# A change to a kernel

A Trainium2 kernel in raw Bass. Each change is traced through the code before it is run; then its result is given, and at the end why.

## The inputs

From the reference program:

~~~python
kernel_name = 'mk_cond_seq_d4_seqx_r8_e497c7'
~~~

The reference program's inputs, by name, type and shape:

~~~text
x: float32 [4, 256, 128]
cond_1024: float32 [4, 128]
mask_BxSxSx11_ik0: int32 [4, 256, 256, 11]
L0_cond_W_mod: float32 [128, 768]
L0_cond_b_mod: float32 [768]
L0_cond_W_qkv: float32 [128, 3072]
L0_cond_W_out: float32 [1024, 128]
L0_cond_b_out: float32 [128]
L0_cond_W1: float32 [128, 512]
L0_cond_b1: float32 [512]
L0_cond_W2: float32 [512, 128]
L0_cond_b2: float32 [128]
L1_cond_W_self: float32 [128, 256]
L1_cond_b_self: float32 [128]
L1_cond_w_bias: float32 [11]
L1_cond_b_bias: float32 []
L1_cond_Wq: float32 [2, 128, 128]
L1_cond_bq: float32 [2, 128]
L1_cond_Wk: float32 [2, 128, 128]
L1_cond_bk: float32 [2, 128]
L1_cond_Wout: float32 [2, 16, 8, 128]
L1_cond_bout: float32 [2, 128]
L2_cond_ln_g: float32 [128]
L2_cond_ln_b: float32 [128]
L2_cond_Wg: float32 [128, 128]
L2_cond_bg: float32 [128]
L2_cond_Wb: float32 [128, 128]
L2_cond_bb: float32 [128]
L2_cond_Wqkv: float32 [384, 128]
L2_cond_bqkv: float32 [384]
L2_cond_Wp: float32 [128, 128]
L2_cond_bp: float32 [128]
L2_cond_W1: float32 [512, 128]
L2_cond_b1: float32 [512]
L2_cond_W2: float32 [128, 512]
L2_cond_b2: float32 [128]
L3_cond_Wqkv: float32 [128, 384]
L3_cond_Wproj: float32 [128, 128]
L3_cond_bproj: float32 [128]
L3_cond_W1: float32 [128, 512]
L3_cond_b1: float32 [512]
L3_cond_W2: float32 [512, 128]
L3_cond_b2: float32 [128]
L3_cond_g1: float32 [128]
L3_cond_be1: float32 [128]
L3_cond_g2: float32 [128]
L3_cond_be2: float32 [128]
L3_cond_Wada: float32 [128, 768]
L3_cond_bada: float32 [768]
~~~

## The kernel

This version passes the check below. Parts that the changes do not touch are left out, as marked.

~~~python
import math
from contextlib import ExitStack
import concourse.bass as bass
from concourse import mybir
ALU = mybir.AluOpType
ACT = mybir.ActivationFunctionType
AX_X = mybir.AxisListType.X
F32 = mybir.dt.float32
BF16 = mybir.dt.bfloat16
I32 = mybir.dt.int32
B, T, D = 4, 256, 128
ROOMS = 2
# ... lines 13 to 15 left out
DH0 = 64
DH = D // H
FF = 512
FC = FF // 128
NG, NL = 20, 11
NEG = -9000000000000000.0
MASKED = -1.0e30
EPS = 1e-5
# ... lines 24 to 30 left out
    at, out = 0, {}
# ... lines 32 to 35 left out
W0_AT, W0_N = columns(W0_COLS)
# ... lines 37 to 39 left out
VEC_AT, VEC_N = columns(VEC_COLS)
(SC0A, SH0A, G0A, GB0A, SC0B, SH0B, G0B, GB0B, SC2, SH2, G2, GB2,
 SC3A, SH3A, G3A, GB3A, SC3B, SH3B, G3B, GB3B) = range(20)
MODS = 20
GH = 4
# ... lines 45 to 51 left out
W_PARTS = 4
# ... lines 53 to 56 left out
EXP_LN_SET = "natural_log_exp_and_others"
# ... lines 58 to 83 left out
FM_TICK = 6
# ... lines 85 to 105 left out
def schedule():
    order, ticks, ended = [], {}, {}
    step = 0
    def tick(phase):
# ... lines 110 to 203 left out
MLPS = [p for p in LIGHT_ORDER if p[0] == "mlp"]
# ... lines 205 to 243 left out
        for _ in range(FM_TICK):
# ... lines 245 to 255 left out
        for _ in range(Y_TICK):
# ... lines 257 to 264 left out
        for tick in range(L1_TICKS):
# ... lines 266 to 274 left out
        for _ in range(3):
# ... lines 276 to 284 left out
def cond_seq_kernel(nc, x_t, adj, w0, wqk0, w1, w2, w3, wp2, wproj3, vecs, rows, out_t):
    with ExitStack() as ctx:
        def sb(name, shape, dt=F32):
            return ctx.enter_context(nc.sbuf_tensor(name, shape, dt))
        def sem(name):
            return ctx.enter_context(nc.semaphore(name))
        w0s = sb("w0s", [128, W0_N])
        w1s = sb("w1s", [128, W1_N])
        w2s = sb("w2s", [128, W2_N])
        w3s = sb("w3s", [128, W3_N])
        wpad = {2: sb("wp2s", [128, 4, D]), 3: sb("wproj3s", [128, 4, D])}
        vec = sb("vec", [128, VEC_N])
        bv2 = sb("bv2", [128, D])
        wbias = sb("wbias", [128, NL + 1])
        ident = sb("ident", [128, 128])
        identb = sb("identb", [128, 128], BF16)
        ones = sb("ones", [128, 64])
        eps = sb("eps", [128, 1])
        lnd = sb("lnd", [128, 1])
        zero = sb("zero", [128, 1])
# ... lines 305 to 309 left out
        silu = sb("silu", [128, 3, B])
        raw = sb("raw", [128, 14, B])
        mods_all = sb("mods_all", [128, MODS, B])
        qw_all = sb("qw_all", [1, B, D])
        bq1s = sb("bq1s", [128, 2])
        bout1 = sb("bout1", [128, 1])
        xT = sb("xT", [128, B, T])
# ... lines 317 to 323 left out
        room = sb("room", [128, ROOMS, NT * H * DH0])
        wqk0s = room[:, 0, :].rearrange("p (h n) -> p h n", h=H)
# ... lines 326 to 332 left out
        adj_s = sb("adj_s", [128, ROOMS, 2, NT, NG * NL], I32)
# ... lines 334 to 341 left out
        vbd = room5[:, 0:2 * D].rearrange("p (d c n) -> p d c n", d=2, c=4)
        wT = sb("wT", [128, 2, 4 * D])
# ... lines 344 to 353 left out
        adj_w = room4[:, 0:2 * NT * NG * NL].rearrange("p (d i l) -> p d i l", d=2, l=NL)
# ... lines 355 to 362 left out
        asum = sb("asum", [128, L1_UNITS, H])
        arec = sb("arec", [128, L1_UNITS, H])
        wgt = sb("wgt", [128, 2, H, 32])
# ... lines 366 to 372 stand in the diff
        wbias_in = sem("wbias_in")
        x_loaded = [sem(f"x_loaded{b}") for b in range(B)]
        pads_zero = sem("pads_zero")
        consts = sem("consts")
        consts_step = sem("consts_step")
        more_step = sem("more_step")
        more_consts = sem("more_consts")
        act_exp_c = sem("act_exp_c")
# ... lines 381 to 460 stand in the diff
        adj_loaded = [sem(f"adj_loaded{b}") for b in range(B)]
        stats_ready = sem("stats_ready")
# ... lines 463 to 481 left out
        part_in_dram = [sem(f"part{p}_in_dram") for p in range(PARTS)]
# ... lines 483 to 520 left out
        def bank(key):
            return psum[:, W_BANK + W_BANK_OF[key], :]
# ... lines 523 to 530 left out
        def s_bank(*key):
            return psum[:, S_BANK + S_BANK_OF[key], :]
        def wait_s_bank_free(pe, *key):
            at = S_PLAN.index(key)
            if at >= 2:
                kind, n, *b = S_PLAN[at - 2]
                if kind == "W":
                    pe.wait_ge((w_by_act, w_by_dve)[n % 2], n // 2 + 1)
                    return
                reader, of_batch = {"s": (max_done, 0), "mT": (mT_ready, 0), "G": (g_ready, H // 2),
                                    "V by act": (v_by_act, NT), "V by dve": (v_by_dve, NT)}[kind]
                pe.wait_ge(reader, n + 1 + (of_batch * b[0] if b else 0))
        def w_heads(n):
            return wqk0t[:, :, 4 * DH0 * n:4 * DH0 * (n + 1)].rearrange("p s (h d) -> p s h d", d=DH0)
        def mod(i, b):
            return mods_all[:, i, b:b + 1]
# ... lines 547 to 552 stand in the diff
                    for n in range(NT):
                        nodes = slice(n * 128, (n + 1) * 128)
                        sp.dma_start(adj_s[:, b % ROOMS, 0, n, :].rearrange("p (m l) -> p m l", l=NL),
                                     adj[b, nodes, 0:NG, :]).then_inc(adj_loaded[b], 16)
                        sp.dma_start(adj_s[:, b % ROOMS, 1, n, :].rearrange("p (m l) -> p m l", l=NL),
                                     adj[b, 0:NG, nodes, :].rearrange("m p l -> p m l")).then_inc(adj_loaded[b], 16)
                sp.wait_ge(pads_zero, 2)
                for src, dst in ((wp2, wpad[2]), (wproj3, wpad[3])):
                    by_j = src.rearrange("(g j d) n -> j d g n", g=4, j=4)
                    for j in range(4):
                        sp.dma_start(dst[32 * j:32 * j + DH, :, :], by_j[j]).then_inc(pads_in, 16)
                for a, (_, layer, b) in enumerate(QKVS):
                    r = b % ROOMS
                    if a >= ROOMS:
                        for half in range(2):
                            sp.wait_ge(stack_ready[r][half], 16 * 2 * PARTS * (a // ROOMS))
                    for p in range(PARTS):
                        sp.wait_ge((part1_ready, part2_ready, part3_ready)[p], (2, 1, 1)[p] * (a + 1))
                        for s in range(2):
                            sp.dma_start(scratch[r, s, p].rearrange("d (h t) -> h d t", h=H), parts[:, r, p, s]
                                         ).then_inc(part_in_dram[p], 16)
                    for half in range(2):
                        heads, at = slice(half * H // 2, (half + 1) * H // 2), half * H * T // 2
                        if a < ROOMS:
                            sp.wait_ge(stack_zero, 4 * a + 2)
                        else:
                            sp.wait_ge(st_full, U_BASE[ATTENTIONS[B + a - ROOMS]] + (half + 1) * H // 2)
                        for p in range(PARTS):
                            sp.wait_ge(part_in_dram[p], 16 * 2 * (a + 1))
                            copies = scratch[r, 0, p, :, at:at + H * T // 2].unsqueeze(0).broadcast_to([PARTS, DH, H * T // 2])
                            sp.dma_start(stacks[COPIES * p:COPIES * (p + 1), r, 0, heads].rearrange("c h t -> c (h t)"), copies
                                         ).then_inc(stack_ready[r][half], 16)
                        if a < ROOMS:
                            sp.wait_ge(stack_zero, 4 * a + 4)
                        for o in range(PARTS):
                            sp.dma_start(stacks[COPIES * o:COPIES * (o + 1), r, 1, heads].rearrange("c h t -> c (h t)"),
                                         scratch[r, 1, :, :, at:at + H * T // 2].rearrange("p d n -> (p d) n")
                                         ).then_inc(stack_ready[r][half], 16)
                for b in range(B):
                    sp.wait_ge(x_ready, x_after("mlp", 3, b))
                    sp.dma_start(out_t[b], xT[:, b, :]).then_inc(out_stored, 16)
# ... lines 594 to 599 stand in the diff
                    for i in range(STEPS):
                        yield
                        if 0 <= i - ST_LAG < H and layer == 0:
# ... lines 603 to 606 left out
                            nc.gpsimd.tensor_tensor(pairsum[:, u % SUM_RING, :], pt[:, pt_slot(u), 0:T],
                                                    pt[:, pt_slot(u), T:2 * T], ALU.add
# ... lines 609 to 611 left out
                        if g is not None and layer != 0:
# ... lines 613 to 616 left out
                            nc.gpsimd.tensor_copy(stacks[SHIFT_ROW:128, b % ROOMS, 0, GH * g:GH * (g + 1), :],
                                                  mT[SHIFT_ROW:128, at % 2, :].unsqueeze(1).broadcast_to(
# ... lines 619 to 621 left out
                        if layer == 0 and b >= B - ROOMS and half is not None:
# ... lines 623 to 631 left out
                            if half == 1:
                                by_half = sel[SHIFT_ROW:128].unsqueeze(2).broadcast_to([128 - SHIFT_ROW, GH, NT, 128])
# ... lines 634 to 640 left out
                def layer1(b):
                    first = L1_UNITS * b
                    for _ in range(L1_START):
                        yield
                    for tick in range(L1_TICKS):
                        i = tick - L1_MASK
                        if 0 <= i < L1_UNITS:
# ... lines 648 to 651 left out
                            bias = bias1[:, b, d, t * NG:(t + 1) * NG].unsqueeze(1).broadcast_to([128, H, NG])
                            nc.gpsimd.tensor_tensor(aff[:, i], aff[:, i], bias, ALU.add).then_inc(aff_biased, 1)
                            latest[aff_biased] = first + i + 1
                        w = tick - L1_MAX
                        if 0 <= w < L1_UNITS:
                            pool.wait_ge(amax_ready, first + w + 1)
                            pool.wait_ge(aff_biased, first + w + 1)
                            nc.gpsimd.tensor_tensor(aff[:, w], aff[:, w],
                                                    amax[:, w, :].unsqueeze(2).broadcast_to([128, H, NG]),
                                                    ALU.subtract).then_inc(aff_shifted, 1)
                            latest[aff_shifted] = first + w + 1
                        if tick in L1_WEIGHTS:
                            w = L1_WEIGHTS.index(tick)
# ... lines 665 to 667 left out
                            nc.gpsimd.tensor_tensor(wgt[:, w % 2, :, 0:NG], aff[:, w],
                                                    arec[:, w, :].unsqueeze(2).broadcast_to([128, H, NG]),
                                                    ALU.mult).then_inc(wgt_ready, 1)
                            latest[wgt_ready] = first + w + 1
                        yield
                def norm(name, b):
                    for _ in range(3):
                        yield
                    gb = {"0a": GB0A, "0b": GB0B, "2a": GB2, "2b": SH2, "3a": GB3A, "3b": GB3B}[name]
                    updates = x_before(("norm", name, b))
                    if updates:
# ... lines 679 to 684 stand in the diff
                    a = QKVS.index(("qkv", layer, b))
                    for _ in range(4):
                        yield
# ... lines 688 to 694 left out
                done = [0]
                def step(ins):
                    done[0] += 1
                    ins.then_inc(more_step, 1)
                    pool.wait_ge(more_step, done[0])
                step(nc.gpsimd.memset(sel[:], 0.0))
                for at in (0, GH, DH0, DH0 + GH, SHIFT_ROW, SHIFT_ROW + GH):
                    step(nc.gpsimd.affine_select(out=sel[:], in_=sel[:], compare_op=ALU.not_equal, fill=1.0, base=-at,
                                                 pattern=[[-1, GH], [0, 128]], channel_multiplier=1))
                step(nc.gpsimd.memset(mask_qk[:], 0.0))
                step(nc.gpsimd.memset(mask_kq[:], 0.0))
                step(nc.gpsimd.affine_select(out=mask_qk[:], in_=mask_qk[:], compare_op=ALU.is_ge, fill=MASKED, base=0,
                                             pattern=[[-1, 128]], channel_multiplier=1))
                step(nc.gpsimd.affine_select(out=mask_kq[:], in_=mask_kq[:], compare_op=ALU.is_ge, fill=MASKED, base=0,
                                             pattern=[[1, 128]], channel_multiplier=-1))
                step(nc.gpsimd.memset(mask1[:], 1.0))
                step(nc.gpsimd.affine_select(out=mask1[:], in_=mask1[:], compare_op=ALU.is_ge, fill=0.0, base=0,
                                             pattern=[[-DH, H], [0, NG]], channel_multiplier=1))
                step(nc.gpsimd.affine_select(out=mask1[:], in_=mask1[:], compare_op=ALU.is_ge, fill=0.0, base=DH - 1,
                                             pattern=[[DH, H], [0, NG]], channel_multiplier=-1))
                by_head = mask2[:, :].rearrange("p (h g) -> p h g", g=DH)
                step(nc.gpsimd.memset(mask2[:], 1.0))
                step(nc.gpsimd.affine_select(out=by_head, in_=by_head, compare_op=ALU.is_ge, fill=0.0, base=0,
                                             pattern=[[-32, 4], [0, DH]], channel_multiplier=1))
                step(nc.gpsimd.affine_select(out=by_head, in_=by_head, compare_op=ALU.is_ge, fill=0.0, base=31,
                                             pattern=[[32, 4], [0, DH]], channel_multiplier=-1))
# ... lines 721 to 723 left out
                nc.gpsimd.memset(wgt[:], 0.0).then_inc(more_consts, 1)
                nc.gpsimd.memset(wpad[2][:], 0.0).then_inc(pads_zero, 1)
                nc.gpsimd.memset(wpad[3][:], 0.0).then_inc(pads_zero, 1)
# ... lines 727 to 732 stand in the diff
                    yield
                    act.wait_ge(mv_ready, NT * (n + 1))
                    nc.scalar.activation(lnv[:], mv[:, :, 1], ACT.Ln, bias=eps[:, 0:1]
                                         ).then_inc(lnv_ready, 1)
                    act.wait_ge(lnv_ready, n + 1)
# ... lines 738 to 757 stand in the diff
                        nc.scalar.copy(qk0b[:, b % ROOMS, n], qk0[:, b % ROOMS, n]).then_inc(gb_ready, 1)
                    for t in range(NT):
                        if b >= ROOMS:
                            act.wait_ge(pt_used, U_BASE[0, b - ROOMS] + H)
                        act.wait_ge(v_full, 2 * (NT * b + t) + 1)
                        nc.scalar.copy(v0[:, b % ROOMS, t, 0:512], s_bank("V by act", t, b)).then_inc(v_by_act, 1)
                        yield
                        yield
                def attention(layer, b):
                    width = NT * T if layer != 3 else T + 128
                    for i in range(STEPS):
                        yield
                        g = mT_step(layer, i)
                        if g is not None:
                            at = G_BASE[layer, b] + g
                            act.wait_ge(mT_full, at + 1)
                            rows = s_bank("mT", at)[:, 0:T // 2].bitcast(BF16)
                            if layer == 0:
                                nc.scalar.copy(mT[:, at % 2, :], rows).then_inc(mT_ready, 1)
                            else:
                                if at - 2 >= FIRST_LATE_G:
                                    act.wait_ge(mT_spread, at - 2 - FIRST_LATE_G + 1)
                                nc.scalar.copy(mT[SHIFT_ROW:128, at % 2, :], rows[SHIFT_ROW:128]).then_inc(mT_ready, 1)
                        if 0 <= i - ST_LAG < H:
# ... lines 782 to 787 left out
                            nc.scalar.activation(pt[:, pt_slot(u), 0:width], psum[:, ST_BANK + u % 2, 0:width],
                                                 ACT.Exp, scale=EXP_SCALE[layer]).then_inc(pt_ready, 1)
                        o = o_at(layer, i)
                        if o is not None:
                            o += O_BASE[layer, b]
                            if layer == 0:
# ... lines 794 to 796 left out
                                sums = psum[:, O_BANK + o % 2, T:2 * T]
# ... lines 798 to 802 left out
                            nc.scalar.activation(rden[:, o % 2, :], rden[:, o % 2, :], ACT.Exp, scale=-1.0,
                                                 bias=(lnd if layer == 2 else zero)[:, 0:1]).then_inc(rden_ready, 1)
                        yield
                def mlp(layer, b):
                    yield
                    nc.scalar.preload_act_table_set(GELU_SET)
                    for c in range(FC):
                        key = ("ff", layer, c // 2, b)
                        wait_full(act, key)
                        done = FC * MLPS.index(("mlp", layer, b)) + c + 1
                        nc.scalar.activation(ff[:, c, :], bank(key)[:, (c % 2) * T:(c % 2 + 1) * T], ACT.Gelu,
                                             bias=col(0, "b1_0" if layer == 0 else "b1_3", c)
# ... lines 815 to 817 left out
                def layer1(b):
# ... lines 819 to 822 left out
                    nc.scalar.activation(sfT[:], bank(("sf", b))[:, 0:T], ACT.Identity, bias=col(0, "b_self")
# ... lines 824 to 828 left out
                    for d in range(2):
                        nc.scalar.activation(q1T[:, d], bank(("q1", b))[:, d * T:(d + 1) * T], ACT.Identity,
                                             bias=bq1s[:, d:d + 1], scale=float(DH) ** -0.5
                                             ).then_inc(q1_ready, 1)
                    read_by["q1", b] = (q1_ready, 2 * (b + 1))
                    for _ in range(L1_START - 5):
                        yield
                    for tick in range(L1_TICKS):
                        w = tick - L1_EXP
                        if 0 <= w < L1_UNITS:
                            act.wait_ge(aff_shifted, first + w + 1)
                            nc.scalar.activation(aff[:, w], aff[:, w], ACT.Exp).then_inc(aff_exp, 1)
                        if tick in L1_COPY:
                            w = L1_COPY.index(tick)
# ... lines 843 to 846 left out
                            nc.scalar.copy(wT[:, w % 2, :], bank(key)).then_inc(wT_ready, 1)
                            read_by[key] = (wT_ready, first + w + 1)
                        yield
                def qkv(layer, b):
# ... lines 851 to 859 left out
                    for s, name in enumerate("qk"):
                        nc.scalar.activation(parts[:, b % ROOMS, 0, s], bank(key)[:, s * T:(s + 1) * T], ACT.Identity,
                                             bias=col(0, f"b{name}2") if layer == 2 else zero[:, 0:1]
                                             ).then_inc(part1_ready, 1)
                    yield
# ... lines 865 to 875 stand in the diff
                    nc.vector.scalar_tensor_tensor(out=xT[:, b], in0=bank(key)[:, 0:T], scalar=mod(gate, b),
                                                   in1=xb[:, b], op0=ALU.mult, op1=ALU.add
                                                   ).then_inc(x_ready, 1)
                    read_by[key] = (x_ready, x_updates)
                def norm(name, b):
                    sc = {"0a": SC0A, "0b": SC0B, "2a": SC2, "2b": SC2, "3a": SC3A, "3b": SC3B}[name]
# ... lines 882 to 885 left out
                    for t in range(NT):
                        nc.vector.bn_stats(stats[:, t, :], bank(tok)[:, t * 128:(t + 1) * 128]
                                           ).then_inc(stats_ready, 1)
# ... lines 889 to 894 stand in the diff
                    dve.wait_ge(mv_ready, NT * (n + 1))
                    for t in range(NT):
                        nc.vector.tensor_scalar(xn[:, t, :], bank(tok)[:, t * 128:(t + 1) * 128],
                                                mv[:, t, 0:1], rstd[:, t:t + 1], ALU.subtract, ALU.mult
# ... lines 899 to 904 stand in the diff
                    if name == "2b":
                        dve.wait_ge(xb_ready, xb_at[b])
                        nc.vector.scalar_tensor_tensor(out=xT[:, b], in0=bank(fm)[:, 0:T], scalar=mod(sc, b),
                                                       in1=xb[:, b], op0=ALU.mult, op1=ALU.add
                                                       ).then_inc(x_ready, 1)
# ... lines 910 to 916 stand in the diff
                    for n in range(H // 2):
                        if b >= ROOMS and n == 0:
                            dve.wait_ge(st_full, U_BASE[0, b - ROOMS] + H)
                        dve.wait_ge(g_full, H // 2 * b + n + 1)
                        nc.vector.tensor_copy(qk0[:, b % ROOMS, n], s_bank("G", n, b).rearrange(
                            "p (s t) -> p s t", s=2)).then_inc(g_ready, 1)
                        yield
                    for t in range(NT):
# ... lines 925 to 928 left out
                        nc.vector.tensor_copy(v0[:, b % ROOMS, t, 512:1024], s_bank("V by dve", t, b)).then_inc(v_by_dve, 1)
                        yield
                def attention(layer, b):
                    for i in range(STEPS):
                        for h in score_heads(layer, i):
# ... lines 934 to 936 left out
                            bk = s_bank("s", u)
# ... lines 938 to 945 left out
                            if j == GH - 1:
# ... lines 947 to 956 left out
                                if layer == 0:
                                    halves = m2[:, g].rearrange("p q (r c) -> p q r c", r=2)
                                    hi, lo = halves[:, :, :, 0:GH], halves[:, :, :, GH:2 * GH]
                                    neg = negm[:, g, 0:NT].unsqueeze(2).broadcast_to([128, NT, 2, GH])
# ... lines 961 to 975 left out
                        if o is not None:
# ... lines 977 to 979 left out
                            nc.vector.tensor_tensor(oT[:, b % ROOMS, c, :], psum[:, O_BANK + o % 2, 0:T],
                                                    rden[:, o % 2, :], ALU.mult).then_inc(o_done, 1)
# ... lines 982 to 990 left out
                def late_mods():
                    yield
                    done = [0]
                    def step(ins):
                        done[0] += 1
                        ins.then_inc(late_step, 1)
                        dve.wait_ge(late_step, done[0])
                    wait_full(dve, ("mods",))
                    step(nc.vector.tensor_tensor(raw[:, 6:14, :], bank(("mods",))[:, 0:8 * B].rearrange(
                        "p (c b) -> p c b", b=B), col(0, "mods", 6, 8).unsqueeze(2).broadcast_to([128, 8, B]), ALU.add))
# ... lines 1001 to 1020 left out
                def edges(b):
                    adj_m = [adj_s[:, b % ROOMS, d].rearrange("p i (m l) -> p (i m) l", l=NL) for d in range(2)]
                    wb = wbias[:, 0:NL].unsqueeze(1).broadcast_to([128, NT * NG, NL])
                    dve.wait_ge(wbias_in, 16)
# ... lines 1025 to 1027 left out
                    for d in range(2):
                        yield
                        nc.vector.tensor_tensor(adj_w[:, d], adj_m[d], wb, ALU.mult).then_inc(adjw_ready, 1)
                    for d in range(2):
                        yield
                        nc.vector.tensor_reduce(cond1[:, d], adj_m[d], AX_X, ALU.add).then_inc(cond_step, 1)
                    for d in range(2):
                        yield
                        dve.wait_ge(adjw_ready, 2 * b + d + 1)
                        nc.vector.tensor_reduce(vb1[:, d], adj_w[:, d], AX_X, ALU.add).then_inc(cond_step, 1)
# ... lines 1038 to 1048 left out
                def layer1(b):
# ... lines 1050 to 1081 left out
                    for tick in range(L1_TICKS):
                        if tick in L1_ADD:
# ... lines 1084 to 1088 left out
                            nc.vector.tensor_tensor(sfb[:, t * 128:(t + 1) * 128], bank(key)[:, 0:128],
                                                    sfb[:, t * 128:(t + 1) * 128], ALU.add).then_inc(y1_sum, 1)
                            read_by[key] = (y1_sum, NT * b + t + 1)
                        i = tick - L1_MASK
                        if 0 <= i < L1_UNITS:
# ... lines 1094 to 1096 left out
                            nc.vector.tensor_tensor(aff[:, i], bank(("s1", i, b))[:, 0:H * NG].rearrange(
                                "p (h m) -> p h m", h=H), keep, ALU.mult).then_inc(aff_masked, 1)
                            read_by["s1", i, b] = (aff_masked, first + i + 1)
                        w = tick - L1_MAX
# ... lines 1101 to 1103 left out
                        w = tick - L1_SUM
                        if 0 <= w < L1_UNITS:
                            dve.wait_ge(aff_exp, first + w + 1)
                            nc.vector.tensor_reduce(asum[:, w, :], aff[:, w], AX_X, ALU.add).then_inc(asum_ready, 1)
                            dve.wait_ge(asum_ready, first + w + 1)
                            nc.vector.reciprocal(arec[:, w, :], asum[:, w, :]).then_inc(arec_ready, 1)
                        if tick == L1_TICKS - 1:
                            dve.wait_ge(y1_sum, NT * (b + 1))
                            nc.vector.scalar_tensor_tensor(out=xT[:, b], in0=sfb[:], scalar=0.0, in1=xT[:, b],
                                                           op0=ALU.max, op1=ALU.add).then_inc(x_ready, 1)
                        yield
                def qkv(layer, b):
# ... lines 1116 to 1122 left out
                    for s, name in enumerate("qk"):
                        nc.vector.scalar_tensor_tensor(out=rest[:, b % ROOMS, s], in0=bank(qk)[:, s * T:(s + 1) * T],
                                                       scalar=col(0, f"b{name}2") if layer == 2 else zero[:, 0:1],
                                                       in1=parts[:, b % ROOMS, 0, s], op0=ALU.add, op1=ALU.subtract
# ... lines 1127 to 1134 left out
                    for t in range(NT):
                        src = bank(v)[:, t * D:(t + 1) * D].rearrange("p (h d) -> p h d", h=H)
                        if layer == 2:
                            ins = nc.vector.tensor_tensor(vpad[:, vroom, t, :, 0:DH], src,
                                                          bv2[:, :].rearrange("p (h d) -> p h d", h=H), ALU.add)
                        else:
# ... lines 1141 to 1152 stand in the diff
                        pe.wait_ge(x_ready, x_before(("norm", name, b)))
                    else:
                        pe.wait_ge(x_loaded[b], 16)
                    key = ("tok", name, b)
                    wait_free(pe, key)
                    for t in range(NT):
# ... lines 1159 to 1164 stand in the diff
                    wait_free(pe, key)
                    pe.wait_ge(xn_ready, NT * (n + 1))
                    for t in range(NT):
                        ins = nc.tensor.transpose(bank(key)[:, t * 128:(t + 1) * 128], xn[:, t, :], ident[:])
                    done(ins, key)
# ... lines 1170 to 1186 stand in the diff
                                                   wqk0t[:, s, 128 * n:128 * (n + 1)], hT0[:, b % H_ROOMS],
                                                   start=True, stop=True)
                        ins.then_inc(g_full, 1)
                        yield
                    pe.wait_ge(w0_in, 16)
                    for t in range(NT):
                        for n, key in enumerate((("V by act", t, b), ("V by dve", t, b))):
                            wait_s_bank_free(pe, *key)
                            at = W0_AT["v"][0] + 512 * n
                            nc.tensor.matmul(s_bank(*key), hT0[:, b % H_ROOMS, t * 128:(t + 1) * 128],
                                             w0s[:, at:at + 512], start=True, stop=True).then_inc(v_full, 1)
                            yield
                def attention(layer, b):
# ... lines 1200 to 1204 left out
                    def scores(h):
                        u = u_base + h
                        bk = s_bank("s", u)
                        wait_s_bank_free(pe, "s", u)
                        keys, qs = stacks[0:STACK_ROWS, b % ROOMS, 1, h], stacks[0:STACK_ROWS, b % ROOMS, 0, h]
                        for q in range(NT):
# ... lines 1211 to 1213 left out
                            else:
# ... lines 1215 to 1217 left out
                                ins = nc.tensor.matmul(bk[:, at + q * 128:at + (q + 1) * 128], identb[:], mask_qk[:],
                                                       start=False, stop=True)
                        ins.then_inc(s_full, 1)
                    def score_pair(pair):
# ... lines 1222 to 1224 left out
                        for q in range(NT):
                            for h in pair:
                                half = slice(DH0 * (h % 2), DH0 * (h % 2 + 1))
                                ins = nc.tensor.matmul(s_bank("s", u_base + h)[:, q * T:(q + 1) * T],
# ... lines 1229 to 1232 left out
                    def shift_rows(g):
                        wait_s_bank_free(pe, "mT", g_base + g)
                        pe.wait_ge(m2_ready, g_base + g + 1)
                        dst = s_bank("mT", g_base + g)[:, 0:T // 2].bitcast(BF16)
                        for q in range(NT):
                            ins = nc.tensor.transpose(dst[:, q * 128:(q + 1) * 128], m2[:, (g_base + g) % 2, q, :],
                                                      identb[:])
                        ins.then_inc(mT_full, 1)
                    def scores_t(h):
                        u = u_base + h
                        g, j = g_base + h // GH, h % GH
                        bk = psum[:, ST_BANK + u % 2, :]
# ... lines 1245 to 1247 left out
                        for k in range(NT):
# ... lines 1249 to 1253 left out
                            if layer == 3:
                                ins = nc.tensor.matmul(bk[:, at:at + 128], identb[:], mask_kq[:], start=False, stop=True)
                        ins.then_inc(st_full, 1)
                    def turned_pair(pair):
# ... lines 1258 to 1260 left out
                            pe.wait_ge(pt_ready, u)
                        pe.wait_ge(g_ready, H // 2 * b + pair[0] // 2 + 1)
                        if pair[0] % GH == 0:
# ... lines 1264 to 1269 stand in the diff
                                nc.tensor.matmul(psum[:, ST_BANK + h % 2, k * T:(k + 1) * T],
                                                 qk0[half, b % ROOMS, h // 2, 1, k * 128:(k + 1) * 128],
                                                 qk0[half, b % ROOMS, h // 2, 0, :], start=True, stop=False)
                            for h in pair:
                                half = slice(DH0 * (h % 2), DH0 * (h % 2 + 1))
                                ins = nc.tensor.matmul(psum[:, ST_BANK + h % 2, k * T:(k + 1) * T],
# ... lines 1276 to 1278 left out
                    def values(heads):
# ... lines 1280 to 1287 left out
                        bk = psum[:, O_BANK + o % 2, :]
# ... lines 1289 to 1291 left out
                        for k in range(NT):
                            for h in heads:
                                at = m * (h % hpo)
                                lhs = v0[:, b % ROOMS, k, h * DH0:(h + 1) * DH0] if layer == 0 else vpad[:, vroom, k, h, :]
# ... lines 1296 to 1304 left out
                        for h in heads:
                            at = m * (h % hpo)
                            u = u_base + h
                            nc.tensor.matmul(bk[at:at + m, T:2 * T], ones[:, 0:m],
# ... lines 1309 to 1336 left out
                def late_mods():
                    cond = col(0, "cond", 0, B)
                    pe.wait_ge(weights_in, 16 * 4)
# ... lines 1340 to 1386 left out
                        ins = nc.tensor.matmul(bank(key)[:, 0:T], ws[:, at["w2"][0] + c * 128:at["w2"][0] + (c + 1) * 128],
                                               ff[:, c, :], start=(c == 0), stop=(c == FC - 1))
                    done(ins, key)
                    yield
                def layer1(b):
                    first = L1_UNITS * b
                    def w1(name, d=0):
# ... lines 1394 to 1483 left out
def kernel(**inputs):
# ... lines 1485 to 1497 left out
    wqk0 = np.stack([qkv0[:, 0:hd].T.reshape(H, DH0, D), qkv0[:, hd:2 * hd].T.reshape(H, DH0, D)])
# ... lines 1499 to 1531 left out
~~~

## The check

Each version is built for the chip and then run in the instruction-level simulator with its race detector on. The run must end, and the outputs must be finite and agree with the reference within bounds. A version can fail by a data race, a semaphore race, a deadlock, NaN or inf, wrong values, a read of memory that it has not written, or a refusal by the build. The simulator fills memory that was never written with NaN and refuses most reads of bytes that still belong to an earlier tile.

## Change 1, to the kernel above

~~~diff
--- before.py
+++ after.py
@@ -366,7 +366,8 @@
         psum = ctx.enter_context(nc.psum_tensor("psum", [128, 8, 512], F32))
         S_BANK, ST_BANK, O_BANK, W_BANK = 0, 2, 4, 6
         scratch = nc.dram_tensor("scratch", [ROOMS, 2, PARTS, DH, H * T], BF16).ap()
-        first_in = sem("first_in")
+        vec_in = sem("vec_in")
+        mod_in = sem("mod_in")
         wqk_in = sem("wqk_in")
         weights_in = sem("weights_in")
         w0_in = sem("w0_in")
@@ -381,80 +382,12 @@
         silu_ready = sem("silu_ready")
         setup_step = sem("setup_step")
         mods_full = sem("mods_full")
+        mods_ready = sem("mods_ready")
         w_full = sem("w_full")
         w_by_act = sem("w_by_act")
         w_by_dve = sem("w_by_dve")
         def col(at, name, i=0, n=1):
             return vec[:, VEC_AT[name][0] + i:VEC_AT[name][0] + i + n]
-        with nc.Block() as block:
-            @block.sync
-            def _(sp):
-                mod0 = slice(*W0_AT["mod"])
-                sp.dma_start(vec[:], vecs).then_inc(first_in, 16)
-                sp.dma_start(w0s[:, mod0], w0[:, mod0]).then_inc(first_in, 16)
-                sp.dma_start(xT[:, 0, :], x_t[0]).then_inc(x_loaded[0], 16)
-                for s in range(2):
-                    sp.dma_start(wqk0s[s * DH0:(s + 1) * DH0], wqk0[:, s]).then_inc(wqk_in, 16)
-                for b in range(1, B):
-                    sp.dma_start(xT[:, b, :], x_t[b]).then_inc(x_loaded[b], 16)
-                sp.dma_start(w0s[:, mod0.stop:], w0[:, mod0.stop:]).then_inc(w0_in, 16)
-                sp.dma_start(wbias[:], rows[0:1, D:D + NL + 1].broadcast_to([128, NL + 1])).then_inc(wbias_in, 16)
-                sp.dma_start(w1s[:], w1).then_inc(weights_in, 16)
-                sp.dma_start(w2s[:], w2).then_inc(weights_in, 16)
-                sp.dma_start(w3s[:], w3).then_inc(weights_in, 16)
-                sp.dma_start(bv2[:], rows[0:1, 0:D].broadcast_to([128, D])).then_inc(weights_in, 16)
-            @block.gpsimd
-            def _(pool):
-                done = [0]
-                def step(ins):
-                    done[0] += 1
-                    ins.then_inc(consts_step, 1)
-                    pool.wait_ge(consts_step, done[0])
-                step(nc.gpsimd.memset(ident[:], 0.0))
-                step(nc.gpsimd.affine_select(out=ident[:], in_=ident[:], compare_op=ALU.not_equal, fill=1.0, base=0,
-                                             pattern=[[-1, 128]], channel_multiplier=1))
-                nc.gpsimd.tensor_copy(identb[:], ident[:]).then_inc(consts, 1)
-                nc.gpsimd.memset(zero[:], 0.0)
-                nc.gpsimd.memset(eps[:], EPS)
-                nc.gpsimd.memset(lnd[:], -0.5 * math.log(D))
-                nc.gpsimd.memset(ones[:], 1.0).then_inc(consts, 1)
-            @block.scalar
-            def _(act):
-                act.wait_ge(first_in, 32)
-                nc.scalar.activation(silu[:, 0, :], col(0, "cond", 0, B), ACT.Exp, scale=-1.0).then_inc(act_exp_c, 1)
-            @block.vector
-            def _(dve):
-                done = [0]
-                def step(ins):
-                    done[0] += 1
-                    ins.then_inc(setup_step, 1)
-                    dve.wait_ge(setup_step, done[0])
-                dve.wait_ge(first_in, 32)
-                dve.wait_ge(act_exp_c, 1)
-                step(nc.vector.tensor_scalar(silu[:, 1, :], silu[:, 0, :], 1.0, None, ALU.add))
-                step(nc.vector.reciprocal(silu[:, 2, :], silu[:, 1, :]))
-                nc.vector.tensor_tensor(silu[:, 0, :], silu[:, 2, :], col(0, "cond", 0, B), ALU.mult).then_inc(silu_ready, 1)
-                dve.wait_ge(mods_full, 1)
-                step(nc.vector.tensor_tensor(raw[:, 0:6, :], psum[:, 2, 0:6 * B].rearrange("p (c b) -> p c b", b=B),
-                                             col(0, "mods", 0, 6).unsqueeze(2).broadcast_to([128, 6, B]), ALU.add))
-                def block_mods(base, sc, sh, gate, bias):
-                    nc.vector.tensor_scalar(mods_all[:, base, :], raw[:, sc, :], 1.0, None, ALU.add)
-                    nc.vector.tensor_copy(mods_all[:, base + 1, :], raw[:, sh, :])
-                    nc.vector.tensor_copy(mods_all[:, base + 2, :], raw[:, gate, :])
-                    step(nc.vector.tensor_scalar(mods_all[:, base + 3, :], raw[:, gate, :], bias, None, ALU.mult))
-                block_mods(SC0A, 1, 0, 2, col(0, "b_out0"))
-                block_mods(SC0B, 4, 3, 5, col(0, "b2_0"))
-                nc.vector.tensor_scalar(bq1s[:], col(0, "bq1", 0, 2), float(DH) ** -0.5, None, ALU.mult)
-                nc.vector.tensor_tensor(bout1[:], col(0, "bout1", 0), col(0, "bout1", 1), ALU.add)
-            @block.tensor
-            def _(pe):
-                pe.wait_ge(first_in, 32)
-                pe.wait_ge(silu_ready, 1)
-                for c in range(6):
-                    at = W0_AT["mod"][0] + D * c
-                    mm = nc.tensor.matmul(psum[:, 2, B * c:B * c + B], w0s[:, at:at + D], silu[:, 0, :],
-                                          start=True, stop=True)
-                mm.then_inc(mods_full, 1)
         pads_in = sem("pads_in")
         late_step = sem("late_step")
         work_full = [sem(f"work_full{i}") for i in range(2)]
@@ -547,6 +480,21 @@
         with nc.Block() as block:
             @block.sync
             def _(sp):
+                mod0 = slice(*W0_AT["mod"])
+                sp.dma_start(vec[:], vecs).then_inc(vec_in, 16)
+                sp.dma_start(xT[:, 0, :], x_t[0]).then_inc(x_loaded[0], 16)
+                sp.dma_start(w0s[:, mod0], w0[:, mod0]).then_inc(mod_in, 16)
+                for s in range(2):
+                    sp.dma_start(wqk0s[s * DH0:(s + 1) * DH0], wqk0[:, s]).then_inc(wqk_in, 16)
+                sp.wait_ge(wqk_in, 16 * 2)
+                for b in range(1, B):
+                    sp.dma_start(xT[:, b, :], x_t[b]).then_inc(x_loaded[b], 16)
+                sp.dma_start(w0s[:, mod0.stop:], w0[:, mod0.stop:]).then_inc(w0_in, 16)
+                sp.dma_start(wbias[:], rows[0:1, D:D + NL + 1].broadcast_to([128, NL + 1])).then_inc(wbias_in, 16)
+                sp.dma_start(w1s[:], w1).then_inc(weights_in, 16)
+                sp.dma_start(w2s[:], w2).then_inc(weights_in, 16)
+                sp.dma_start(w3s[:], w3).then_inc(weights_in, 16)
+                sp.dma_start(bv2[:], rows[0:1, 0:D].broadcast_to([128, D])).then_inc(weights_in, 16)
                 for b in range(B):
                     if b >= ROOMS:
                         sp.wait_ge(cond_step, 7 * (b - ROOMS) + 4)
@@ -594,6 +542,16 @@
                 sp.wait_ge(out_stored, 16 * B)
             @block.gpsimd
             def _(pool):
+                nc.gpsimd.memset(ident[:], 0.0).then_inc(consts_step, 1)
+                pool.wait_ge(consts_step, 1)
+                nc.gpsimd.affine_select(out=ident[:], in_=ident[:], compare_op=ALU.not_equal, fill=1.0, base=0,
+                                        pattern=[[-1, 128]], channel_multiplier=1).then_inc(consts_step, 1)
+                pool.wait_ge(consts_step, 2)
+                nc.gpsimd.tensor_copy(identb[:], ident[:]).then_inc(consts, 1)
+                nc.gpsimd.memset(zero[:], 0.0)
+                nc.gpsimd.memset(eps[:], EPS)
+                nc.gpsimd.memset(lnd[:], -0.5 * math.log(D))
+                nc.gpsimd.memset(ones[:], 1.0).then_inc(consts, 1)
                 zeros = [0]
                 latest = {}
                 def attention(layer, b):
@@ -679,6 +637,7 @@
                         pool.wait_ge(x_ready, updates)
                     else:
                         pool.wait_ge(x_loaded[b], 16)
+                        pool.wait_ge(mods_ready, 1)
                     nc.gpsimd.tensor_scalar(xb[:, b], xT[:, b], mod(gb, b), None, ALU.add).then_inc(xb_ready, 1)
                     latest[xb_ready] = NORMS.index(("norm", name, b)) + 1
                 def qkv(layer, b):
@@ -727,6 +686,10 @@
                 walk(dict(attention=attention, norm=norm, layer1=layer1, qkv=qkv), light_first=True)
             @block.scalar
             def _(act):
+                nc.scalar.preload_act_table_set(EXP_LN_SET)
+                act.wait_ge(vec_in, 16)
+                act.wait_ge(consts, 2)
+                nc.scalar.activation(silu[:, 0, :], col(0, "cond", 0, B), ACT.Exp, scale=-1.0).then_inc(act_exp_c, 1)
                 def norm(name, b):
                     n = NORMS.index(("norm", name, b))
                     yield
@@ -738,20 +701,23 @@
                     nc.scalar.activation(rstd[:], lnv[:], ACT.Exp, scale=-0.5).then_inc(rstd_ready, 1)
                     if name == "2b":
                         return
-                    for _ in range(FM_TICK - 1):
+                    for tick in range(FM_TICK - 1):
+                        if (name, b, tick) == ("0a", 0, 1):
+                            for n in range(0, W_PARTS, 2):
+                                act.wait_ge(w_full, n + 1)
+                                nc.scalar.copy(w_heads(n), s_bank("W", n).rearrange("p (h s d) -> p s h d", s=2, d=DH0)
+                                               ).then_inc(w_by_act, 1)
                         yield
                     fm, sc = ("fm", name, b), {"0a": SC0A, "0b": SC0B, "2a": SC2, "3a": SC3A, "3b": SC3B}[name]
                     wait_full(act, fm)
+                    if name == "0a":
+                        act.wait_ge(mods_ready, 1)
                     if name == "0a" and b >= H_ROOMS:
                         act.wait_ge(v_full, 2 * NT * (b - H_ROOMS + 1))
                     nc.scalar.activation(hT0[:, b % H_ROOMS] if name == "0a" else hL[:], bank(fm)[:, 0:T], ACT.Identity,
                                          scale=mod(sc, b), bias=mod(sc + 1, b)).then_inc(h_ready, 1)
                     read_by[fm] = (h_ready, h_after(name, b))
                 def gv(b):
-                    for n in range(0, W_PARTS if b == 0 else 0, 2):
-                        act.wait_ge(w_full, n + 1)
-                        nc.scalar.copy(w_heads(n), s_bank("W", n).rearrange("p (h s d) -> p s h d", s=2, d=DH0)
-                                       ).then_inc(w_by_act, 1)
                     for n in range(H // 2):
                         yield
                         act.wait_ge(g_ready, H // 2 * b + n + 1)
@@ -865,11 +831,32 @@
                     yield
                     act.wait_ge(rest_ready, 2 * (a + 1))
                     nc.scalar.copy(parts[:, b % ROOMS, 1], rest[:, b % ROOMS]).then_inc(part2_ready, 1)
-                nc.scalar.preload_act_table_set(EXP_LN_SET)
                 walk(dict(norm=norm, gv=gv, attention=attention, mlp=mlp, layer1=layer1, qkv=qkv), light_first=True)
             @block.vector
             def _(dve):
                 xb_at = [0] * B
+                steps = [0]
+                def setup(ins):
+                    steps[0] += 1
+                    ins.then_inc(setup_step, 1)
+                    dve.wait_ge(setup_step, steps[0])
+                def silu_of_cond():
+                    dve.wait_ge(vec_in, 16)
+                    dve.wait_ge(act_exp_c, 1)
+                    setup(nc.vector.tensor_scalar(silu[:, 1, :], silu[:, 0, :], 1.0, None, ALU.add))
+                    setup(nc.vector.reciprocal(silu[:, 2, :], silu[:, 1, :]))
+                    nc.vector.tensor_tensor(silu[:, 0, :], silu[:, 2, :], col(0, "cond", 0, B), ALU.mult).then_inc(silu_ready, 1)
+                def first_mods():
+                    dve.wait_ge(mods_full, 1)
+                    setup(nc.vector.tensor_tensor(raw[:, 0:6, :], psum[:, 2, 0:6 * B].rearrange("p (c b) -> p c b", b=B),
+                                                  col(0, "mods", 0, 6).unsqueeze(2).broadcast_to([128, 6, B]), ALU.add))
+                    for base, sc, sh, gate, bias in ((SC0A, 1, 0, 2, "b_out0"), (SC0B, 4, 3, 5, "b2_0")):
+                        nc.vector.tensor_scalar(mods_all[:, base, :], raw[:, sc, :], 1.0, None, ALU.add)
+                        nc.vector.tensor_copy(mods_all[:, base + 1, :], raw[:, sh, :])
+                        nc.vector.tensor_copy(mods_all[:, base + 2, :], raw[:, gate, :])
+                        setup(nc.vector.tensor_scalar(mods_all[:, base + 3, :], raw[:, gate, :], col(0, bias), None, ALU.mult))
+                    nc.vector.tensor_scalar(bq1s[:], col(0, "bq1", 0, 2), float(DH) ** -0.5, None, ALU.mult)
+                    nc.vector.tensor_tensor(bout1[:], col(0, "bout1", 0), col(0, "bout1", 1), ALU.add).then_inc(mods_ready, 1)
                 def gated(key, b, gate, x_updates):
                     wait_full(dve, key)
                     dve.wait_ge(xb_ready, xb_at[b])
@@ -889,6 +876,8 @@
                     for t in range(NT):
                         dve.wait_ge(stats_ready, NT * n + t + 1)
                         nc.vector.bn_aggr(mv[:, t, :], stats[:, t, :]).then_inc(mv_ready, 1)
+                    if (name, b) == ("0a", 0):
+                        first_mods()
                     yield
                     yield
                     dve.wait_ge(rstd_ready, n + 1)
@@ -899,6 +888,11 @@
                                                 ).then_inc(xn_ready, 1)
                     read_by[tok] = (xn_ready, NT * (n + 1))
                     xb_at[b] = n + 1
+                    if (name, b) == ("0a", 0):
+                        for n in range(1, W_PARTS - 1, 2):
+                            dve.wait_ge(w_full, n + 1)
+                            nc.vector.tensor_copy(w_heads(n), s_bank("W", n).rearrange("p (h s d) -> p s h d", s=2, d=DH0)
+                                                  ).then_inc(w_by_dve, 1)
                     for _ in range(FM_TICK - 2):
                         yield
                     wait_full(dve, fm)
@@ -910,7 +904,7 @@
                         read_by[fm] = (x_ready, x_after("norm", "2b", b))
                     yield
                 def gv(b):
-                    for n in range(1, W_PARTS if b == 0 else 0, 2):
+                    for n in range(W_PARTS - 1, W_PARTS if b == 0 else 0):
                         dve.wait_ge(w_full, n + 1)
                         nc.vector.tensor_copy(w_heads(n), s_bank("W", n).rearrange("p (h s d) -> p s h d", s=2, d=DH0)
                                               ).then_inc(w_by_dve, 1)
@@ -1141,12 +1135,29 @@
                             ins = nc.vector.tensor_copy(vpad[:, vroom, t, :, 0:DH], src)
                         ins.then_inc(vpad_ready, 1)
                     read_by[v] = (vpad_ready, NT * (a + 1))
+                silu_of_cond()
                 walk({"late mods": late_mods} | dict(norm=norm, gv=gv, attention=attention, project=project, mlp=mlp, edges=edges,
                           layer1=layer1, qkv=qkv), light_first=True)
             @block.tensor
             def _(pe):
                 def done(ins, key):
                     ins.then_inc(work_full[W_BANK_OF[key]], 1)
+                pe.wait_ge(consts, 2)
+                def first_mods():
+                    pe.wait_ge(mod_in, 16)
+                    pe.wait_ge(vec_in, 16)
+                    pe.wait_ge(silu_ready, 1)
+                    for c in range(6):
+                        at = W0_AT["mod"][0] + D * c
+                        ins = nc.tensor.matmul(psum[:, 2, B * c:B * c + B], w0s[:, at:at + D], silu[:, 0, :],
+                                               start=True, stop=True)
+                    ins.then_inc(mods_full, 1)
+                def turn_weights(n):
+                    pe.wait_ge(wqk_in, 16 * 2)
+                    wait_s_bank_free(pe, "W", n)
+                    for j in range(4):
+                        ins = nc.tensor.transpose(s_bank("W", n)[:, j * 128:(j + 1) * 128], wqk0s[:, 4 * n + j, :], ident[:])
+                    ins.then_inc(w_full, 1)
                 def norm(name, b):
                     n = NORMS.index(("norm", name, b))
                     if x_before(("norm", name, b)):
@@ -1159,6 +1170,10 @@
                         ins = nc.tensor.transpose(bank(key)[:, t * 128:(t + 1) * 128], xT[:, b, t * 128:(t + 1) * 128],
                                                   ident[:])
                     done(ins, key)
+                    if (name, b) == ("0a", 0):
+                        first_mods()
+                        for n in range(W_PARTS - 1):
+                            turn_weights(n)
                     for _ in range(FM_TICK):
                         yield
                     key = ("fm", name, b)
@@ -1170,17 +1185,11 @@
                     yield
                 def gv(b):
                     if b == 0:
-                        pe.wait_ge(wqk_in, 16 * 2)
-                        for n in range(W_PARTS):
-                            wait_s_bank_free(pe, "W", n)
-                            for j in range(4):
-                                ins = nc.tensor.transpose(s_bank("W", n)[:, j * 128:(j + 1) * 128],
-                                                          wqk0s[:, 4 * n + j, :], ident[:])
-                            ins.then_inc(w_full, 1)
-                        pe.wait_ge(w_by_act, W_PARTS // 2)
-                        pe.wait_ge(w_by_dve, W_PARTS // 2)
+                        turn_weights(W_PARTS - 1)
                     pe.wait_ge(h_ready, h_after("0a", b))
                     for n in range(H // 2):
+                        if b == 0 and n % 2 == 0:
+                            pe.wait_ge((w_by_act, w_by_dve)[n // 2 % 2], n // 4 + 1)
                         wait_s_bank_free(pe, "G", n, b)
                         for s in range(2):
                             ins = nc.tensor.matmul(s_bank("G", n, b)[:, s * T:(s + 1) * T],
@@ -1264,6 +1273,7 @@
                             pe.wait_ge(mT_ready, g + 1)
                         if u == 0:
                             pe.wait_ge(more_consts, 1)
+                            pe.wait_ge(mods_ready, 1)
                         for k in range(NT):
                             for h in pair:
                                 half = slice(DH0 * (h % 2), DH0 * (h % 2 + 1))
~~~

### Trace

1. Inventory, in the diff's order.
   - Semaphores: `first_in` becomes `vec_in` and `mod_in`; `mods_ready` is new.
   - The first `nc.Block()` and its ending are gone.
   - Sync: the loads move into the main block, with a new wait on `wqk_in`.
   - Pool: the constants `ident`, `identb`, `zero`, `eps`, `lnd`, `ones` move; `norm` waits `mods_ready`.
   - Scalar: the table preload and the exponential of `cond` come first; W copies 0 and 2 move into `norm("0a", 0)`; `h` waits `mods_ready`.
   - Vector: `silu_of_cond` runs before the walk; `first_mods` and W copy 1 go into norm; copy 3 stays in `gv`.
   - Tensor: `first_mods` (PSUM bank 2) and `turn_weights` 0 to 2 (banks 0, 1) go into norm; part 3 stays in `gv`; G waits are split; `turned_pair` waits `mods_ready` at `u == 0`.

2. Names and operands. The printed code still using `first_in` was all in the removed block. `s_bank`, `w_heads` and `wait_s_bank_free` are defined before the main block. The tensor function's `done(ins, key)` is untouched, and its `first_mods` increments through `ins.then_inc(mods_full, 1)`. Pool touches only SBUF. The moved PSUM reads are on Vector and Scalar, both allowed, each with one PSUM tensor input. Nothing here stops a build.

3. Who waited on the removed block's end for `vec`? Scalar has `act.wait_ge(vec_in, 16)` ahead of its walk. Vector waits in `silu_of_cond()` before its walk. Tensor waits in `first_mods`, inside the first norm. Its `late_mods` reads `col(0, "cond", 0, B)` behind `weights_in` 64. The walk order is left out; with norm 0a of batch 0 first in the queue, the earlier wait on `vec_in` covers it. Pool's printed reads use `mod(gb, b)`, not `vec`.

4. Constants. Is `zero`, with no increment, covered by `consts` 2? The `ones` memset comes later on Pool. Each Q7 core takes its share in order, and completion needs all eight cores, so the count on `ones` also follows `zero`, `eps` and `lnd`. The `identb` copy supplies the other count. The affine select and the copy each have a `consts_step` wait in front. Scalar and Tensor both wait 2. Vector reads `zero` only in `qkv`, long after `dve.wait_ge(rstd_ready, n + 1)`, whose producer on Scalar followed the `consts` wait. That chain holds.

5. The silu chain. Scalar writes `silu[:, 0]` and increments `act_exp_c`. Vector waits 1, writes slot 1 (`setup_step` 1, waited), then slot 2 (2, waited), then rewrites slot 0 and increments `silu_ready`. Tensor waits `silu_ready` 1, `mod_in` 16 and `vec_in` 16, runs six matmuls into columns 0 to 23 of bank 2, each with `start=True` on its own columns, and the last increments `mods_full`. Matmuls complete in program order, per the Trainium skill's TensorE page, so one increment covers six.

6. The modulation values. Vector waits `mods_full`, writes `raw` 0 to 5 (step 3, waited), then two groups of four, each ending in a waited step (4, 5). `bq1s` follows, and `bout1` carries `mods_ready`. The Trainium skill's PSUM page calls the Vector queue strict FIFO, so the last completion follows the earlier ones. Readers: Pool for 0a waits `mods_ready`; Scalar waits it before `mod(sc, b)`, and `bq1s` in layer1 is later on that queue. Pool's other norms wait `x_ready`, downstream of h. Can Vector read `bout1` unsynchronised with its own write? Its later waits on `work_full` come from Tensor work that waited `h_ready`, which followed `mods_ready` on Scalar.

7. Bank 2 reuse. Attention's first ST write is `turned_pair` with h 0 and 1: banks 2 and 3. The new `pe.wait_ge(mods_ready, 1)` at `u == 0` stands before those matmuls, and `mods_ready` comes after Vector's `raw` read. Banks 0, 1, 6 and 7 are not bank 2, so the turns, tok and fm cannot collide with that read.

8. The turned weights, by hand. Parts 0 and 1 go to banks 0 and 1 with no wait (plan index below 2). Part 2: plan entry 0 is W 0, so wait `w_by_act` 1. Part 3: W 1, so wait `w_by_dve` 1. Scalar: n=0 waits `w_full` 1, n=2 waits 3. Vector: `range(1, 3, 2)` is n=1, waiting 2; in `gv`, `range(3, 4)` is n=3, waiting 4. Each part is copied once, and both counts reach 2.

9. Does that cycle? Tensor stops at part 2 until Scalar copies part 0. Scalar first needs `mv_ready` 2, which Vector gives before it enters `first_mods`, and `mods_full` precedes part 0 on Tensor. Scalar then passes rstd, yields, copies part 0; Tensor does part 2; Scalar takes part 2. Vector waits `rstd_ready` 1, writes xn, waits `w_full` 2, already past. One hazard: if Scalar reached norm 0a of batch 1 and its `mv_ready` 4 before tick 1 of batch 0, Tensor's token transpose for batch 1 would sit behind part 2. That wait is in the second trip of batch 1's norm and the copy in the third trip of batch 0's, so batch 1 would have to start about as early as batch 0. The starting ticks are left out, so this cannot be shown either way.

10. G matmuls. Columns `128 * n` against parts of 256: n=0,1 use part 0, n=2,3 part 1, n=4,5 part 2, n=6,7 part 3. The wait at n=0 is act 1; n=2, dve 1; n=4, act `4//4+1` = 2; n=6, dve 2. These match. For banks, if G 0 follows W 3 in the plan, G 0 waits W 2 (act 2) and G 1 waits W 3 (dve 2). Vector's copy 3 needs only `w_full` 4, issued before G 0.

11. SBUF life of the weights. `wqk0s` is room 0. `turn_weights` waits `wqk_in` 32, the total of two loads. Should v0 share the room (those lines are left out), its writers wait `v_full`, incremented by Tensor matmuls issued after part 3's transposes, and Tensor completes in order. `wqk0t`'s placement is left out; its writes now come earlier, and no printed line shows another owner at that time.

12. Sync queue. The new wait on `wqk_in` depends only on DMAs already issued ahead of it. The later `x_loaded`, `w0_in`, `wbias_in` and `weights_in` keep totals 16, 16, 16 and 64. `V` still waits `w0_in`, disjoint from the `mod0` columns under `mod_in`. No partial count is waited for.

13. Weighing. No printed line yields a fault. The riskiest new access is the matmul output in bank 2, against the later attention writes; `pe.wait_ge(mods_ready, 1)` at `u == 0` closes it. What remains is the unseen walk order (a possible stall between parts 2 and batch 1) and the unseen home of `wqk0t`. The forecast is that it will pass; should it fail, a deadlock or a race would be likeliest.

Verdict before the run: it passes the check (chance of passing: 82 in 100).

### Result

The version deadlocked.

~~~text
DeadlockException: Deadlock detected!
simulate(): machine quiescent with 10 timeline(s) still parked — deadlock:
  Core 0: PE waits for DVE, DVE waits for PE.
  Core 0: PE is stuck at I-4339 (Matmult, kernel.py:1183): xn_ready (Sem135) is 2 and must be >= 6. DVE I-2696 (TensorScalarPtr, kernel.py:886) would add 1, but comes 12 instructions after I-2675, where DVE is stuck; 45 more instructions would add to it.
  Core 0: DVE is stuck at I-2675 (EventSemaphore, just before kernel.py:909): work_full0 (Sem125) is 1 and must be >= 2. PE I-4340 (Matmult, kernel.py:1183) would add 1, but comes 1 instruction after I-4339, where PE is stuck; 91 more instructions would add to it.
  Core 0: ACT is stuck at I-1200 (EventSemaphore, just before kernel.py:717): work_full0 (Sem125) is 1 and must be >= 2. PE I-4340 (Matmult, kernel.py:1183) would add 1, but comes 1 instruction after I-4339, where PE is stuck; 91 more instructions would add to it.
  Core 0: PL is stuck at I-430 (TensorTensor, kernel.py:565): pt_ready (Sem169) is 0 and must be >= 1. ACT I-1239 (Activation, kernel.py:754) would add 1, but comes 21 instructions after I-1200, where ACT is stuck; 191 more instructions would add to it.
  Core 0: SP is stuck at I-76 (DMACopy, kernel.py:503): cond_step (Sem177) is 0 and must be >= 4. DVE I-2811 (TensorReduce, kernel.py:1027) would add 1, but comes 82 instru
~~~

## Trying a fix

PE's `norm` sets `n = NORMS.index(...)`, which its later `pe.wait_ge(xn_ready, NT * (n + 1))` needs. The change put `for n in range(W_PARTS - 1):` between them, in the same function. With `W_PARTS = 4` it leaves `n` at 2, so norm "0a" of batch 0 waits 2 * 3 = 6 instead of 2. `xn_ready` is 2, from that norm on DVE. Behind PE's wait stand the transpose that completes "fm" and its `work_full0` increment to 2, for which DVE and ACT wait; PL and SP wait downstream. The message is cut in SP's line. The repair must keep the norm's index through the turns, so the loop variable gets another name. ACT and DVE also reuse `n` in `norm`, but no line of theirs reads the index afterwards; those loops can stay.

~~~diff
--- before.py
+++ after.py
@@ -1173,6 +1173,6 @@
                     if (name, b) == ("0a", 0):
                         first_mods()
-                        for n in range(W_PARTS - 1):
-                            turn_weights(n)
+                        for part in range(W_PARTS - 1):
+                            turn_weights(part)
                     for _ in range(FM_TICK):
                         yield
~~~

With the index still 0, PE waits for `xn_ready` 2, which is already reached, issues the "fm" transposes and raises `work_full0` to 2, freeing DVE and ACT. The turns keep their arguments 0 to 2, and no space or semaphore total changes. The first hang may have hidden a later fault in the split G waits, bank 2 or the unseen place of `wqk0t`; the printed counts agree, so passing is likely. Chance of passing: 88 in 100.

The patched version passed the check.

The pass confirms that the overwritten index was the whole fault in the simulator, and that the risks named in the forecast hid no second one; it was not run on a chip. The patch cures the fault: all three turns keep their place and arguments, and no wait or overlap is given up. Saving the norm's index under another name at the top of PE's `norm`, and using that name in the `xn_ready` wait, would also do.

## Why change 1 failed

The rule is Python scoping: a `for` loop assigns its variable in the enclosing function, so a later threshold computed from that name takes the loop's last value. Before the change the turns stood in `gv`, a separate generator, where their `n` could not touch the index held by `norm`. A chip would hang too, because the threshold is built into the program and the engine that must meet it waits on the blocked one (not run).

The trace in hindsight. Step 8 ran the loop `for n in range(W_PARTS - 1)` for its banks and copies only, and step 9 went on to batch 1's timing. No step visited the next use of `n`, so the `fm` wait was assumed to ask still for norm 0's count.

Step 9's stop at part 2 did clear, and the real one came at the following `fm` transposes. Its closing question about batch 1's start was not the failure. Its trip numbers there are one too low: Scalar's `norm` yields twice before the `mv_ready` wait, so the wait is in the third trip and the copy in the fourth; the distance of one trip holds. Step 13's "No printed line yields a fault" is false, although it named deadlock as one of the likeliest failures. The W counts in step 8 hold, and the patched version leaves them as they are.

To carry over. When a change inserts a loop into a function or generator that builds instructions, check whether its loop variable is already a local there, and recompute every later wait threshold or index that uses that name.
